# A change to a kernel

A Trainium2 kernel in raw Bass. Each change is traced through the code before it is run; then its result is given, and at the end why.

## The inputs

From the reference program:

~~~python
kernel_name = 'mk_adaln_ffn_d1_seqx_r4_66b874'
~~~

The reference program's inputs, by name, type and shape:

~~~text
x: float32 [4, 512, 512]
cond_2048: float32 [4, 512]
L0_cond_W_emb: float32 [512, 1024]
L0_cond_b_emb: float32 [1024]
L0_cond_g_norm: float32 [512]
L0_cond_W_qkv: float32 [512, 1536]
L0_cond_g_q: float32 [32]
L0_cond_g_k: float32 [32]
L0_cond_W_out: float32 [512, 512]
L0_ffn_ln1_w: float32 [512]
L0_ffn_ln2_w: float32 [512]
L0_ffn_kv_d_w: float32 [512, 128]
L0_ffn_q_d_w: float32 [512, 128]
L0_ffn_k_u_w: float32 [128, 256]
L0_ffn_v_u_w: float32 [128, 512]
L0_ffn_q_u_w: float32 [128, 256]
L0_ffn_rope_k_w: float32 [512, 256]
L0_ffn_rope_q_w: float32 [128, 256]
L0_ffn_o_w: float32 [512, 512]
L0_ffn_sh_gate: float32 [512, 256]
L0_ffn_sh_up: float32 [512, 256]
L0_ffn_sh_down: float32 [256, 512]
L0_ffn_r_gate: float32 [7, 512, 256]
L0_ffn_r_up: float32 [7, 512, 256]
L0_ffn_r_down: float32 [7, 256, 512]
L0_ffn_router_w: float32 [512, 7]
L0_ffn_router_b: float32 [7]
~~~

## The kernel

This version passes the check below. Parts that the changes do not touch are left out, as marked.

~~~python
from contextlib import ExitStack
import math
import numpy as np
import concourse.bass as bass
from concourse import mybir
F32 = mybir.dt.float32
F32R = mybir.dt.float32r
I32 = mybir.dt.int32
ALU = mybir.AluOpType
ACT = mybir.ActivationFunctionType
AX = mybir.AxisListType
P = 128
B, S, D = 4, 512, 512
NT, NC = S // P, D // P
H, DH = 16, 32
# ... lines 16 to 18 left out
NE, NR = 8, 7
NI = INNER // P
HPG, NG = P // DH, H * DH // P
SCALE = float(DH) ** -0.5
SCALING = 8.0
EPS_COND, EPS_FFN = 1e-6, 1e-5
NEG = -1e30
MAGIC = 0x5F3759DF
# ... lines 27 to 32 stand in the diff
LEAD = 2 * NT
LAG = 2
NX = 4
def phase(k):
    return 1 if k < B else 2
def before_heads(j):
    keys = [("square", j, t) for t in range(NT)] + [("norm", j, n) for n in range(4)]
    keys += [("scale", j, n) for n in range(2)] + [("x", j, c) for c in range(NC)]
    for n in range(2 * NT):
        keys += [("qk", j, n)] + ([("hsum", j, n - 1)] if n else [])
    keys += [("hsum", j, 2 * NT - 1)] + [("v", j, t) for t in range(NT)]
    keys += [("hnorm", j, n) for n in range(4)] + [("hscale", j, n) for n in range(3)]
    return keys + [("turn", j, g, c) for g in range(NG) for c in "kq"]
def beside_heads(k):
# ... lines 47 to 66 stand in the diff
                put(o + 18 + 2 * n, "router", i, n)
    if j < NB:
        for t in range(NT):
            put(1 + t, "square", j, t)
# ... lines 71 to 87 left out
    elif j < NB:
# ... lines 89 to 92 left out
        for n in range(2 * NT):
            put(19 + n, "qk", j, n)
            put(20 + n, "rope", j, n)
        for t in range(NT):
            put(28 + t, "v", j, t)
# ... lines 98 to 103 stand in the diff
    if k == B:
        for n in range(4):
            put(51 + n, "wo2", n)
    if k == NB - 1:
        for n in range(NC + NI):
            put(40 + n, "ws", n)
    return at
# ... lines 111 to 123 stand in the diff
    IN_ORDER += BESIDE[M_ // STEPS_H].get(M_ % STEPS_H, [])
# ... lines 125 to 131 stand in the diff
NSHARED = B * NT
NROUTED = (2 * B * S - NR) // P + NR
NTILES = NSHARED + NROUTED
EARLY = 12
ROUTED = range(EARLY, EARLY + NROUTED)
SPARE = P
# ... lines 138 to 141 left out
SMALL_AT, TILES_AT, TILES_SIZE = 1152, 8160, 24576
WEIGHTS_AT, SBUF_END = TILES_AT + TILES_SIZE, 229344
class Ring:
    def __init__(self, name, sem, banks, no=None):
# ... lines 146 to 150 left out
    def bank(self, m):
        return self.banks[self.item(m) % self.n]
    def wait_free(self, eng, m):
        m = self.item(m)
        if m >= self.n:
            eng.wait_ge(self.free[m % self.n], m // self.n)
    def wait_full(self, eng, m):
        m = self.item(m)
        eng.wait_ge(self.full[m % self.n], m // self.n + 1)
    def wait_read(self, eng, m):
        m = self.item(m)
        eng.wait_ge(self.free[m % self.n], m // self.n + 1)
    def filled(self, ins, m):
        ins.then_inc(self.full[self.item(m) % self.n], 1)
    def cleared(self, ins, m):
        ins.then_inc(self.free[self.item(m) % self.n], 1)
def build(nc, x_d, cond_d, wemb_d, bemb_d, gnorm_d, wqkv_d, gq_d, gk_d, wout_d, ln1_d, ln2_d, kvd_d,
          qd_d, ku_d, vu_d, qu_d, rk_d, rq_d, ow_d, gate_d, up_d, down_d, rw_d, rb_d, cos_d, sin_d,
          out_d):
    dram = lambda name, shape: nc.dram_tensor(name, shape, F32, kind="Internal").ap()
    x1_s = dram("x1_s", (B, P, NT, D))
    acc_s = dram("acc_s", (B * S + SPARE, D))
    x2_s = dram("x2_s", (B * S + SPARE, D))
    by_batch = lambda t: t[0:B * S].rearrange("(b t p) n -> b p t n", t=NT, p=P)
    split_s = dram("split_s", (NG, P, 4, S))
    with ExitStack() as ctx:
        sem = lambda name: ctx.enter_context(nc.semaphore(name))
        psum = ctx.enter_context(nc.psum_tensor("psum", [P, 8, 512], F32))
        at = lambda name, where, shape, dt=F32: nc.alloc_sbuf_tensor_at(name, shape, dt, offset=where)
# ... lines 180 to 186 left out
        small = Strip(SMALL_AT)
        ident, identr = small("ident", [P, P]), small("identr", [P, P], F32R)
# ... lines 189 to 191 left out
        mask = small("mask", [P, P], F32R)
        rope = small("rope", [P, 2, NT, RD])
        modall = small("modall", [P, B, 2 * NC])
        gqk = small("gqk", [P, 1])
# ... lines 196 to 202 stand in the diff
        row_of = small("row_of_slot", [P, NROUTED], I32)
        w_of = small("weight_of_slot", [P, NROUTED])
        expert_of = small("expert_of_tile", [P, NROUTED], I32)
        assert small.where <= TILES_AT
        heads_ = Strip(TILES_AT)
        qk = heads_("qk", [P, NT, 2 * D])
        probs = heads_("probs", [P, NX, S])
# ... lines 210 to 217 left out
        first = Strip(WEIGHTS_AT)
        w1h, w1l = first("w1_hi", [P, NC, 3 * D], F32R), first("w1_lo", [P, NC, 3 * D], F32R)
        w1_raw = at("w1_raw", first.where - 4 * NC * 3 * D, [P, NC, 3 * D])
        o1h, o1l = first("wout_hi", [P, NC, D], F32R), first("wout_lo", [P, NC, D], F32R)
        o1_raw = at("wout_raw", first.where - 4 * NC * D, [P, NC, D])
# ... lines 223 to 228 left out
        o2_raw = at("wo_raw", second.where - 4 * NC * D, [P, NC, D])
        res = second("res", [P, NT, D])
        ln2row = second("ln2_row", [P, D])
        assert second.where <= first.where
# ... lines 233 to 248 stand in the diff
        erh, erl = last_("routed_hi", [P, NR, NC + NI, 512], F32R), last_("routed_lo", [P, NR, NC + NI, 512], F32R)
        ew_size = 4 * (NC + NI) * 512
        er_lo_at = last_.where - NR * ew_size
        ew_raw = [at(f"expert{e}_raw", er_lo_at + e * ew_size, [P, NC + NI, 512]) for e in range(NR)]
# ... lines 253 to 275 left out
        c_ok, r_ok = sem("constants_ready"), sem("rounded_constants_ready")
        step = sem("dve_steps")
        vT, wemb_ld, mod_mm = sem("vectors_turned"), sem("w_emb_loaded"), sem("modulation_product")
        rw_ok, rw_hi, rw_lo = (sem(f"router_weights_{x}") for x in ("scaled", "hi", "lo"))
# ... lines 280 to 286 stand in the diff
        h_sq, h_n = sem("h_squares"), sem("h_normalized")
# ... lines 288 to 295 left out
        pv_mm = sem("pv_products")
        y1_st = sem("x1_stored")
        r_ld, acc_ok, acc_st, x2_st = sem("residuals_loaded"), sem("acc_ready"), sem("acc_stored"), sem("x2_rows_stored")
        lg_ok = sem("logits_ready")
        ring = Ring("ring", sem, (0, 1), RING_NO)
# ... lines 301 to 303 left out
        es_ld, es_hi, es_lo = (sem(f"shared_{x}") for x in ("loaded", "hi", "lo"))
# ... lines 305 to 315 left out
        XB, GB, HB, YB = (4, 5), (2, 3), 6, 7
        X2_SLOT, ROUTER_SLOT, UPTO_SLOT, COUNT_SLOT, TABLE_SLOT = 1, (2, 3), 4, 5, (6, 7)
# ... lines 318 to 327 stand in the diff
            return 2 * k + g // 2 + 1
        block = ctx.enter_context(nc.Block())
        @block.sync
        def _(sp):
# ... lines 332 to 342 left out
            def load_stack(k, g):
# ... lines 344 to 346 left out
                src = split_s[g].rearrange("(h p) c t -> p h c t", p=DH)
# ... lines 348 to 352 left out
            def load_x(j):
                if j:
                    ring.wait_full(sp, ("x", j - 1, NC - 1))
                if j < B:
                    src = x_d[j].rearrange("(t p) n -> p t n", p=P)
                else:
                    src = x1_s[j - B]
                    sp.wait_ge(y1_st, 16 * (j - B + 1))
                sp.dma_start(xt[:, :, :], src).then_inc(x_ld, 16)
            def store_x1(i):
                for t in (NT - 2, NT - 1):
                    ring.wait_read(sp, ("out", i, t))
# ... lines 365 to 372 stand in the diff
                sp.dma_start(yt[:, :, :], x_d[i - B].rearrange("(t p) n -> p t n", p=P)).then_inc(r_ld, 16)
                sp.dma_start(res[:, :, :], x1_s[i - B]).then_inc(r_ld, 16)
            def store_acc(i):
                sp.wait_ge(acc_ok, NT * (i - B + 1))
# ... lines 377 to 385 stand in the diff
                sp.dma_start(vrow[row:row + rows, :], src.rearrange("(c p) -> c p", p=P)).then_inc(v_ld, 16)
            for row, src in ((32, gq_d), (33, gk_d)):
                sp.dma_start(vrow[row:row + 1, :].rearrange("a (h d) -> a h d", d=DH),
                             src.rearrange("(a d) -> a d", a=1).unsqueeze(1).broadcast_to([1, HPG, DH])).then_inc(v_ld, 16)
# ... lines 390 to 397 left out
            sp.wait_ge(c_ok, CONSTANTS)
            for t_ in (acc_s, x2_s):
                sp.dma_start(t_[B * S:, :], oh[:, 0, :].bitcast(F32)).then_inc(spare_set, 16)
# ... lines 401 to 403 left out
                    load_stack(0, g)
# ... lines 405 to 411 stand in the diff
                    load_residuals(i)
                for m in range(STEPS_H):
# ... lines 414 to 417 left out
                    if j < NB and m == 49:
# ... lines 419 to 429 stand in the diff
                            store_split(*key[1:3])
                    if k == B - 2 and m == 43:
                        ring.wait_full(sp, ("v", B - 1, NT - 1))
                        fc = lambda w: w.rearrange("(c p) n -> p c n", p=P)
                        for to, width, src in ((0, 128, kvd_d), (128, 128, qd_d), (256, 256, rk_d)):
                            sp.dma_start(w2_raw[:, 0:2048].rearrange("p (c n) -> p c n", c=NC)[:, :, to:to + width],
                                         fc(src)).then_inc(w2_ld, 16)
# ... lines 437 to 499 left out
        def _(pe):
# ... lines 501 to 507 left out
            def turn(key, src):
                ring.wait_free(pe, key)
                for t in range(NT):
                    last = nc.tensor.transpose(psum[:, ring.bank(key), t * P:(t + 1) * P], src(t), ident[:, :])
                ring.filled(last, key)
# ... lines 513 to 524 left out
            def w2(at_, n):
# ... lines 526 to 530 left out
            def beside(key):
# ... lines 532 to 568 left out
                elif kind == "turn":
                    g, c = at_
                    if g == 0 and c == "k":
# ... lines 572 to 574 left out
                        else:
# ... lines 576 to 594 stand in the diff
                    product(key, o_tokens(t), [(wo[:, c, :], wl_[:, c, :]) for c in range(NC)])
                elif kind == "x2":
# ... lines 597 to 603 stand in the diff
                            ring.wait_read(pe, ("x2", j, c))
# ... lines 605 to 607 left out
                        last = three(psum[0:NE, ring.bank(key), :], [(rwh[:, c, :], rwl[:, c, :]) for c in range(NC)], chans())
                    else:
                        ring.wait_read(pe, ("router", j, 0))
                        ring.wait_free(pe, key)
                        for t in range(NT):
                            last = nc.tensor.transpose(psum[:, ring.bank(key), t * NE:(t + 1) * NE],
                                                       junk[0:NE, t * P:(t + 1) * P], ident[0:NE, 0:NE])
                    ring.filled(last, key)
            def scores(M):
# ... lines 617 to 624 left out
                bank = sq.bank(M)
                st = stack[0:XSTACK, h % NSTK]
                last = nc.tensor.matmul(psum[:, bank, 0:n], st[:, 0, t * P:(t + 1) * P], st[:, 1, 0:n],
                                        start=True, stop=not causal)
                if causal:
                    last = nc.tensor.matmul(psum[:, bank, t * P:n], mask[:, :], identr[:, :], start=False, stop=True)
                sq.filled(last, M)
            def turn_max(h):
# ... lines 633 to 636 left out
                for t in range(NT):
                    last = nc.tensor.transpose(psum[0:1, ring.bank(key), t * P:(t + 1) * P], nmax[:, h % 4, t:t + 1],
                                               ident[:, :])
                ring.filled(last, key)
            def scores_t(M):
# ... lines 642 to 647 left out
                lo = t * P if causal else 0
                bank = sk.bank(M)
                st = stack[0:XSTACK + 1, h % NSTK]
                last = nc.tensor.matmul(psum[:, bank, lo:S], st[:, 1, t * P:(t + 1) * P], st[:, 0, lo:S],
                                        start=True, stop=not causal)
                if causal:
                    last = nc.tensor.matmul(psum[:, bank, lo:lo + P], identr[:, :], mask[:, :], start=False, stop=True)
                sk.filled(last, M)
# ... lines 656 to 683 stand in the diff
                if key in RING_NO:
# ... lines 685 to 702 left out
            def tile_turn(i):
# ... lines 704 to 711 left out
                for c in range(NC):
                    last = nc.tensor.transpose(psum[:, XB[i % 2], c * P:(c + 1) * P], xg[:, i % 2, c * P:(c + 1) * P],
# ... lines 714 to 720 left out
            def gate_up(i, half):
# ... lines 722 to 736 left out
                for c in (2 * half, 2 * half + 1):
# ... lines 738 to 740 left out
                    last = nc.tensor.matmul(out, xth[:, q, c, :], weight(i, 1, c), start=False, stop=(c == NC - 1))
                if half == 1:
                    last.then_inc(g_mm, 1)
            def turn_h(i):
                q = i % 2
                pe.wait_ge(h_v, i + 1)
# ... lines 747 to 753 stand in the diff
                last.then_inc(h_mm, 1)
            def down(i):
                q = i % 2
                pe.wait_ge(h_lo, i + 1)
# ... lines 758 to 764 stand in the diff
                    nc.tensor.matmul(out, htl[:, q, n, :], weight(i, 0, NC + n), start=False, stop=False)
                    last = nc.tensor.matmul(out, hth[:, q, n, :], weight(i, 1, NC + n), start=False, stop=(n == NI - 1))
                last.then_inc(y_mm, 1)
            def routing(s):
# ... lines 769 to 785 left out
                elif s in TABLE_SLOT:
                    k = TABLE_SLOT.index(s)
                    pe.wait_ge(g_step, STEP_TABLE[k])
                    for j in range(B * NT):
                        last = nc.tensor.matmul(psum[:, 1, P:P + 2 * NROUTED], onehot[:, j, :],
                                                load[:, j].rearrange("p a n -> p (a n)"),
                                                start=(k == 0 and j == 0), stop=(k == 1 and j == B * NT - 1))
# ... lines 793 to 799 stand in the diff
            tile_turn(2)
# ... lines 801 to 811 left out
        def _(act):
            def copy(out, src):
                return nc.scalar.activation(out, src, ACT.Copy)
            def bank_of(key):
                ring.wait_full(act, key)
                return psum[:, ring.bank(key), :]
# ... lines 818 to 823 left out
            def beside(key):
                kind, j, *at_ = key
                if kind == "square":
# ... lines 827 to 832 left out
                    act.wait_ge(lg_ok, before(key, "router") // 2)
                    nc.scalar.activation(junk[:, :], xt[:, t, :], ACT.Square, accum_out=sst[:, t:t + 1]).then_inc(x_sq, 1)
                elif kind == "square2":
# ... lines 836 to 838 left out
                        act.wait_ge(h_n, NT * (j - B))
# ... lines 840 to 846 stand in the diff
                    if j < B:
# ... lines 848 to 857 left out
                elif kind == "qk":
# ... lines 859 to 862 left out
                    else:
                        bank = bank_of(key)
                        copy(qk[:, t, c * D:(c + 1) * D].rearrange("p (h d) -> p h d", d=DH)[:, :, 0:RD],
                             bank[:, 0:H * RD].rearrange("p (h d) -> p h d", d=RD)).then_inc(qk_ok, 1)
# ... lines 867 to 869 left out
                        ring.cleared(copy(rp[:, c, :], bank[:, H * RD:]), key)
                elif kind == "v":
# ... lines 872 to 879 stand in the diff
                        act.wait_ge(split_st, 16 * (NG * j + g))
# ... lines 881 to 884 left out
                elif kind == "turn_o":
# ... lines 886 to 898 stand in the diff
                    else:
                        act.wait_ge(w2_ld, 7 * 16)
                    copy(w2h[:, at_:at_ + width], w2_raw[:, at_:at_ + width]).then_inc(w2_hi, 1)
                elif kind == "wo2":
                    act.wait_ge(o2_ld, 32)
                    copy(o2h[:, n, :], o2_raw[:, n, :]).then_inc(o2_hi, 1)
# ... lines 905 to 909 left out
            copy(mask[:, :], vs[:, 0, 0:P]).then_inc(r_ok, 1)
# ... lines 911 to 913 left out
            for c in range(NC):
                act.wait_ge(w1_ld[c // 2], 32)
                copy(w1h[:, c, :], w1_raw[:, c, :]).then_inc(w1_hi, 1)
# ... lines 917 to 925 stand in the diff
            for M in range(NSTEPS):
                k, m = divmod(M, STEPS_H)
                sk.wait_full(act, M)
                if M >= NX:
# ... lines 930 to 942 stand in the diff
                    act.wait_ge(er_ld[n % 2], 48 * (n // 2))
                for at_, src in ((0, gate_d), (INNER, up_d)):
                    act.dma_start(ew_raw[e][:, 0:NC, at_:at_ + INNER],
                                  src[1 + e].rearrange("(c p) i -> p c i", p=P)).then_inc(er_ld[n % 2], 16)
# ... lines 947 to 970 left out
            load_expert(0)
# ... lines 972 to 978 stand in the diff
            act.wait_ge(x2_st, 16 * (B - 1))
# ... lines 980 to 1014 left out
        def _(pool):
            nc.gpsimd.memset(ident[:, :], 0.0).then_inc(c_ok, 1)
            nc.gpsimd.memset(vs[:, :, 0:P], 0.0).then_inc(c_ok, 1)
            nc.gpsimd.memset(ones[:, :], 1.0).then_inc(c_ok, 1)
            nc.gpsimd.memset(below[:, :], 1.0).then_inc(c_ok, 1)
            pool.wait_ge(c_ok, 4)
            nc.gpsimd.affine_select(out=ident[:, :], in_=ident[:, :], compare_op=ALU.not_equal, fill=1.0, base=0,
                                    pattern=[[-1, P]], channel_multiplier=1).then_inc(c_ok, 1)
            nc.gpsimd.affine_select(out=vs[:, 0, 0:P], in_=vs[:, 0, 0:P], compare_op=ALU.is_ge, fill=NEG, base=0,
                                    pattern=[[1, P]], channel_multiplier=-1).then_inc(c_ok, 1)
# ... lines 1025 to 1032 stand in the diff
            def lo_of_value(key, hi, out):
                n = VALUE_NO[key]
                pool.wait_ge(v_hi, n + 1)
                nc.gpsimd.tensor_tensor(out, vs[:, n % 2, :], hi.bitcast(F32), ALU.subtract).then_inc(v_lo, 1)
            def beside(key):
# ... lines 1038 to 1043 left out
                elif kind == "qk" and j < B:
# ... lines 1045 to 1050 left out
                    src = qk[:, t, c * D:(c + 1) * D]
# ... lines 1052 to 1058 left out
                elif kind == "rope":
# ... lines 1060 to 1064 left out
                    nc.gpsimd.tensor_tensor(
                        qk[:, t, c * D:(c + 1) * D].rearrange("p (h d) -> p h d", d=DH)[:, :, RD:DH],
                        r(0), r(1), ALU.add).then_inc(rot_add, 1)
                elif kind == "out" and j >= B:
                    t, = at_
# ... lines 1070 to 1079 stand in the diff
                                            w2h[:, at_:at_ + width].bitcast(F32), ALU.subtract).then_inc(w2_lo, 1)
                elif kind == "wo2":
                    pool.wait_ge(o2_hi, n + 1)
                    nc.gpsimd.tensor_tensor(o2l[:, n, :], o2_raw[:, n, :], o2h[:, n, :].bitcast(F32),
                                            ALU.subtract).then_inc(o2_lo, 1)
                else:
                    pool.wait_ge(es_hi, n + 1)
                    nc.gpsimd.tensor_tensor(esl[:, n, :], es_raw[:, n, :], esh[:, n, :].bitcast(F32),
                                            ALU.subtract).then_inc(es_lo, 1)
            for c in (1, 3):
                pool.wait_ge(w1_hi, c + 1)
                nc.gpsimd.tensor_tensor(w1l[:, c, :], w1_raw[:, c, :], w1h[:, c, :].bitcast(F32),
# ... lines 1092 to 1101 stand in the diff
            for t in range(NT):
                beside(("out", LAST, t))
# ... lines 1104 to 1140 left out
        def _(dve):
# ... lines 1142 to 1149 left out
            link = Chain(step)
# ... lines 1151 to 1178 left out
            def beside(key):
# ... lines 1180 to 1241 left out
                        lo_of(key, split[:, n, :], split[:, n + 1, :])
# ... lines 1243 to 1272 stand in the diff
                    if at_[0] == 0:
                        ring.cleared(V.tensor_copy(junk[0:NE, :], psum[0:NE, ring.bank(key), :]), key)
                    else:
                        V.tensor_tensor(logits[:, (j - B) * NT:(j - B + 1) * NT, :],
                                        psum[:, ring.bank(key), 0:NT * NE].rearrange("p (t e) -> p t e", e=NE),
                                        rb[:, :].unsqueeze(1).broadcast_to([P, NT, NE]), ALU.add).then_inc(lg_ok, 1)
                        dve.wait_ge(lg_ok, j - B + 1)
                        dve.sem_inc(ring.free[RING_NO[key] % 2], 1)
            def maximum(M):
                k, m = divmod(M, STEPS_H)
                t = m % NT
                sq.wait_full(dve, M)
# ... lines 1285 to 1300 stand in the diff
            link(V.memset(rwt[:, :, NR:NE], 0.0))
            link(V.memset(rb[:, NR:NE], 0.0))
# ... lines 1303 to 1308 left out
            for m in range(2 * NC):
                link(V.tensor_scalar(modall[:, :, m], psum[:, 3, m * B:(m + 1) * B], vcol[:, 16 + m:17 + m], None, ALU.add))
            for m in range(NC):
                link(V.tensor_scalar(modall[:, :, m], modall[:, :, m], 1.0, vcol[:, 24 + m:25 + m], ALU.add, ALU.mult))
            dve.wait_ge(r_ok, 2)
# ... lines 1314 to 1334 stand in the diff
                        if key[0] == "w2":
                            n = key[1]
                            if n < NC:
# ... lines 1338 to 1344 stand in the diff
                V.tensor_tensor(xtl[:, i % 2].rearrange("p c t -> p (c t)"), psum[:, XB[i % 2], :],
                                xth[:, i % 2].rearrange("p c t -> p (c t)").bitcast(F32), ALU.subtract).then_inc(x_lo, 1)
# ... lines 1347 to 1376 left out
            def choose():
# ... lines 1378 to 1404 left out
                for d in (1, 2, 4, 8):
                    src, at_ = counts[at_], 2 if at_ == 1 else 1
# ... lines 1407 to 1414 left out
            def place_slots():
# ... lines 1416 to 1421 left out
                for d in (1, 2, 4):
                    src, at_ = ends[at_], 2 if at_ == 1 else 1
# ... lines 1424 to 1450 left out
            def read_tables():
                dve.wait_ge(g_mm_r, 4)
                tok = psum[:, 1, P:P + NROUTED]
                glink(V.tensor_scalar(rtmp[:, :], tok, 0.0, spare1[:, 0:1], ALU.is_equal, ALU.mult))
                glink(V.tensor_tensor(rf[:, :], tok, rtmp[:, :], ALU.add))
                glink(V.tensor_scalar(row_of[:, :], rf[:, :], -1.0, None, ALU.add))
                glink(V.tensor_copy(w_of[:, :], psum[:, 1, P + NROUTED:P + 2 * NROUTED]))
# ... lines 1458 to 1464 stand in the diff
            for s in range(NTILES):
# ... lines 1466 to 1505 left out
    data = dict(inputs)
    for name in ("gate", "up", "down"):
        shared = np.asarray(inputs[f"L0_ffn_sh_{name}"])[None]
        data[name] = np.concatenate([shared, np.asarray(inputs[f"L0_ffn_r_{name}"])], axis=0)
# ... lines 1510 to 1521 left out
~~~

## The check

Each version is built for the chip and then run in the instruction-level simulator with its race detector on. The run must end, and the outputs must be finite and agree with the reference within bounds. A version can fail by a data race, a semaphore race, a deadlock, NaN or inf, wrong values, a read of memory that it has not written, or a refusal by the build. The simulator fills memory that was never written with NaN and refuses most reads of bytes that still belong to an earlier tile.

## Change 1, to the kernel above

~~~diff
--- before.py
+++ after.py
@@ -27,6 +27,9 @@
 XSTACK = 3 * DH
 NSTK = 8
 VW = DH + 1
+NPR = H // 2
+OW = 2 * VW
+STEPS_P = 2 * NT
 NB = 2 * B
 STEPS_H = H * NT
 NSTEPS = NB * STEPS_H
@@ -47,20 +50,19 @@
     i, j, at = k - 1, k + 1, {}
     def put(m, *key):
         at.setdefault(m, []).append(key)
-    if i >= 0:
-        for c in range(NC):
-            put(4 + c, "turn_o", i, c)
     late = j < NB and phase(j) == 2
     if i >= 0:
+        put(4, "back", i, NPR - 1)
+        put(6, "turn_o", i, NC - 1)
         for t in range(NT):
-            put((33 if late else 8) + 2 * t, "out", i, t)
+            put(9 + t, "out", i, t)
         if phase(i) == 2:
             o = 34 if late else 9
             for t in range(NT):
-                put(o + 2 * t, "square2", i, t)
-                put(o + 7 + t, "norm2", i, t)
+                put(10 + t, "square2", i, t)
+                put(15 + t, "norm2", i, t)
             for n in range(2):
-                put(o + 11 + n, "scale2", i, n)
+                put(19 + n, "scale2", i, n)
             for c in range(NC):
                 put(o + 13 + c, "x2", i, c)
             for n in range(2):
@@ -98,6 +100,13 @@
         for g in range(NG):
             for c in "kq":
                 put(32 + 4 * g, "turn", j, g, c)
+    for p in range(NPR - 1):
+        put(STEPS_P * p + 12, "back", k, p)
+        if p % 2:
+            put(STEPS_P * p + 14, "turn_o", k, p // 2)
+    if k == 0:
+        for n in range(NC):
+            put(2 + n, "wo1", n)
     if k == B - 2:
         for n in range(7):
             put(57 + n, "w2", n)
@@ -111,13 +120,13 @@
 FIRST = before_heads(0)
 BESIDE = [beside_heads(k) for k in range(NB)]
 LAST = NB - 1
-AFTER = [("turn_o", LAST, c) for c in range(NC)] + [("out", LAST, t) for t in range(NT)]
+AFTER = [("back", LAST, NPR - 1), ("turn_o", LAST, NC - 1)] + [("out", LAST, t) for t in range(NT)]
 AFTER += [("square2", LAST, t) for t in range(NT)] + [("x2", LAST, c) for c in range(NC)] + [("router", LAST, n) for n in range(2)]
 def max_turn(M):
     return M // NT + 1 if M % NT == 1 and M // NT + 1 < NB * H else None
-def head_done(M):
-    m = M - (NT - 1) - LAG - 1
-    return m // NT if m >= 0 and m % NT == 0 else None
+def pair_done(M):
+    m = M - (STEPS_P - 1) - LAG - 1
+    return m // STEPS_P if m >= 0 and m % STEPS_P == 0 else None
 IN_ORDER = list(FIRST) + [("max", 0)]
 for M_ in range(NSTEPS):
     IN_ORDER += [("max", max_turn(M_))] if max_turn(M_) else []
@@ -125,7 +134,7 @@
 IN_ORDER += AFTER
 def numbered(kinds):
     return {key: n for n, key in enumerate(x for x in IN_ORDER if kinds(x))}
-RING_NO = numbered(lambda x: x[0] in ("max", "x", "qk", "v", "turn", "kv_d", "q_d", "turn_o", "out", "x2", "router"))
+RING_NO = numbered(lambda x: x[0] in ("max", "x", "qk", "v", "turn", "kv_d", "q_d", "back", "turn_o", "out", "x2", "router"))
 VALUE_NO = numbered(lambda x: x[0] in ("x", "turn") and x[1] < B and x[-1] != "k")
 HI_NO = numbered(lambda x: x[0] in ("kv_d", "q_d", "turn_o", "x2") or x[0] in ("x", "turn") and x not in VALUE_NO)
 NV = len(VALUE_NO)
@@ -196,7 +205,7 @@
         sst, rst = small("sst", [P, NT]), small("rst", [P, 2, NT])
         sst2, rst2 = small("sst2", [P, NT]), small("rst2", [P, 2, NT])
         rsh = small("rsh", [P, 2, NT * 2 * H])
-        nmax, rden = small("nmax", [P, 4, NT]), small("rden", [P, 2, NT])
+        nmax, rden = small("nmax", [P, 4, NT]), small("rden", [P, 2, NT, 2])
         rwt = small("rwt", [P, NC, NE])
         rwh, rwl = small("rwh", [P, NC, NE], F32R), small("rwl", [P, NC, NE], F32R)
         rb = small("rb", [P, NE])
@@ -233,16 +242,18 @@
         rest = Strip(first.where)
         split = rest("split", [P, 4, S], F32R)
         xt = rest("xt", [P, NT, D])
-        vals = [rest(f"vals{n}", [P, NT, H * VW]) for n in range(2)]
+        vals = [rest(f"vals{n}", [P, NT, NPR, 3 * VW]) for n in range(2)]
         vs = rest("vs", [P, 2, S])
         stack = rest("stack", [P, NSTK, 2, S], F32R)
         oh, ol = rest("o_hi", [P, NC, S], F32R), rest("o_lo", [P, NC, S], F32R)
-        ots = [rest(f"ot{n}", [P, NT, D]) for n in range(2)]
+        oc = rest("o_chunk", [P, 2, NT, P])
+        ev = rest("o_pair", [P, 2, S])
         yt = rest("yt", [P, NT, D])
         xh, xl = rest("xh", [P, NC, S], F32R), rest("xl", [P, NC, S], F32R)
         junk = rest("junk", [P, S])
         ssh = rest("ssh", [P, NT, 2 * H])
         vrow = junk[:, 0:P]
+        wemb = at("w_emb", rest.where - 4 * (NT * 2 * H + S + 2 * NC * S), [P, NC, 2 * D])
         last_ = Strip(WEIGHTS_AT)
         esh, esl = last_("shared_hi", [P, NC + NI, 512], F32R), last_("shared_lo", [P, NC + NI, 512], F32R)
         es_raw = at("shared_raw", WEIGHTS_AT + 4 * (NC + NI) * 512, [P, NC + NI, 512])
@@ -280,7 +291,7 @@
         spare_set = sem("spare_rows_set")
         w1_ld = [sem(f"w1_loaded{c}") for c in range(2)]
         w1_hi, w1_lo = sem("w1_hi_ready"), sem("w1_lo_ready")
-        o1_ld, o1_hi, o1_lo = (sem(f"wout_{x}") for x in ("loaded", "hi_ready", "lo_ready"))
+        o1_ld, o1_id, o1_hi, o1_lo = (sem(f"wout_{x}") for x in ("loaded", "plus_identity", "hi_ready", "lo_ready"))
         w2_ld, w2_sc, w2_hi, w2_lo = (sem(f"w2_{x}") for x in ("loaded", "scaled", "hi_ready", "lo_ready"))
         o2_ld, o2_hi, o2_lo = (sem(f"wo_{x}") for x in ("loaded", "hi_ready", "lo_ready"))
         x_ld, x_sq, x_n = sem("x_loaded"), sem("x_squares"), sem("x_normalized")
@@ -318,10 +329,10 @@
         STEP_COUNTED, STEP_TABLE = 28, (50, 61)
         SPLIT = [(s, e, h) for e, at_ in zip(EXPERT_ORDER, ((0, 1), (1, 2), (3, 4), (5, 5), (6, 7), (8, 9), (10, 10)))
                  for h, s in enumerate(at_)]
-        HNORM_STEP = [16 + 24 * (j + 1) + (H * (j - 1) + 9 if j else 0) for j in range(B)]
-        CONSTANTS = 11
+        CONSTANTS = 13
         def before(key, kind):
             return sum(x[0] == kind for x in IN_ORDER[:IN_ORDER.index(key)])
+        HNORM_STEP = [16 + 24 * (j + 1) + before(("hnorm", j, 3), "back") for j in range(B)]
         W2_D, W2_KU, W2_Q, W2_VU = 0, 2048, 2304, 2816
         W2_CUT = [(n * 512, 512) for n in range(6)] + [(3072, 256)]
         def group_no(k, g):
@@ -365,8 +376,8 @@
                 sp.dma_start(x1_s[i], yt[:, :, :]).then_inc(y1_st, 16)
             def load_residuals(i):
                 if i > B:
-                    ring.wait_read(sp, ("out", i - 1, NT - 1))
-                    ring.wait_read(sp, ("out", i - 1, NT - 2))
+                    ring.wait_full(sp, ("x2", i - 1, NC - 1))
+                    sp.wait_ge(x2_st, 16 * (i - B))
                     sp.wait_ge(acc_st, 16 * (i - B))
                 else:
                     sp.wait_ge(y1_st, 16 * B)
@@ -377,9 +388,9 @@
                 sp.dma_start(by_batch(acc_s)[i - B], yt[:, :, :]).then_inc(acc_st, 16)
             def store_x2(i):
                 sp.wait_ge(h_n, NT * (i - B + 1))
-                sp.dma_start(by_batch(x2_s)[i - B], ots[i % 2][:, :, :]).then_inc(x2_st, 16)
-            for n, t_ in enumerate((ots[0], yt)):
-                sp.dma_start(t_[:, :, :].rearrange("p a n -> p (a n)").rearrange("p (k n) -> p k n", k=2),
+                sp.dma_start(by_batch(x2_s)[i - B], res[:, :, :]).then_inc(x2_st, 16)
+            for n in range(2):
+                sp.dma_start(wemb[:, 2 * n:2 * n + 2, :],
                              wemb_d.rearrange("(k p) n -> p k n", p=P)[:, 2 * n:2 * n + 2]).then_inc(wemb_ld, 16)
             sp.dma_start(vrow[0:16, :], cond_d.rearrange("b (c p) -> (b c) p", p=P)).then_inc(v_ld, 16)
             for row, rows, src in ((16, 8, bemb_d), (24, 4, gnorm_d), (28, 4, ln1_d)):
@@ -405,7 +416,6 @@
             load_x(1)
             for k in range(NB):
                 i, j = k - 1, k + 1
-                late = j < NB and phase(j) == 2
                 if k:
                     load_stack(k, 1)
                 if i >= B:
@@ -419,11 +429,11 @@
                         load_stack(j, 0)
                     if 1 < j < NB and m == 0:
                         load_x(j)
-                    if i >= 0 and phase(i) == 1 and m == (41 if late else 16):
+                    if i >= 0 and phase(i) == 1 and m == 15:
                         store_x1(i)
-                    if i >= 0 and phase(i) == 2 and m == (41 if late else 16):
+                    if i >= 0 and phase(i) == 2 and m == 16:
                         store_acc(i)
-                    if i >= 0 and phase(i) == 2 and m == (47 if late else 22):
+                    if i >= 0 and phase(i) == 2 and m == 24:
                         store_x2(i)
                     for key in BESIDE[k].get(m, ()):
                         if key[0] == "turn" and key[3] == "q":
@@ -576,19 +586,26 @@
                             pe.wait_ge(rot_add, 2 * NT * (j - B + 1))
                     col = (D if c == "k" else 0) + g * P
                     turn(key, lambda t: qk[:, t, col:col + P])
+                elif kind == "back":
+                    p, = at_
+                    o.wait_read(pe, NPR * j + p)
+                    ring.wait_free(pe, key)
+                    for t in range(NT):
+                        last = nc.tensor.transpose(psum[:, ring.bank(key), t * P:t * P + OW],
+                                                   ev[0:OW, p % 2, t * P:(t + 1) * P], ident[0:OW, 0:OW])
+                    ring.filled(last, key)
                 elif kind == "turn_o":
                     c, = at_
-                    if c == 0:
-                        for h in (H - 2, H - 1):
-                            o.wait_read(pe, H * j + h)
-                    turn(key, lambda t: ots[j % 2][:, t, c * P:(c + 1) * P])
+                    for p in (2 * c, 2 * c + 1):
+                        ring.wait_read(pe, ("back", j, p))
+                    turn(key, lambda t: oc[:, c % 2, t, :])
                 elif kind == "out":
                     t, = at_
                     if t == 0:
                         for c in (NC - 2, NC - 1):
                             ring.wait_read(pe, ("turn_o", j, c))
                         if j == 0:
-                            pe.wait_ge(o1_lo, 2)
+                            pe.wait_ge(o1_lo, NC)
                         if j == B:
                             pe.wait_ge(o2_lo, NC)
                     wo, wl_ = (o1h, o1l) if j < B else (o2h, o2l)
@@ -597,7 +614,7 @@
                     c, = at_
                     if c == 0:
                         pe.wait_ge(h_n, NT * (j - B + 1))
-                    turn(key, lambda t: ots[j % 2][:, t, c * P:(c + 1) * P])
+                    turn(key, lambda t: res[:, t, c * P:(c + 1) * P])
                 elif kind == "router":
                     if at_[0] == 0:
                         for c in (NC - 2, NC - 1):
@@ -656,28 +673,25 @@
             def pv(M):
                 k, m = divmod(M, STEPS_H)
                 h, t = divmod(m, NT)
-                if t == 0:
-                    o.wait_free(pe, M // NT)
+                p, a = divmod(h, 2)
+                first, final = m % STEPS_P == 0, m % STEPS_P == STEPS_P - 1
+                if first:
+                    o.wait_free(pe, M // STEPS_P)
                 if m == 0:
                     for n in (NT - 2, NT - 1):
                         ring.wait_read(pe, ("v", k, n))
                 sk.wait_read(pe, M)
-                for q in range(t if phase(k) == 2 else 0, NT):
-                    last = nc.tensor.matmul(psum[:, o.bank(M // NT), q * P:q * P + VW],
-                                            probs[:, M % NX, q * P:(q + 1) * P], vals[k % 2][:, t, h * VW:(h + 1) * VW],
-                                            start=(t == 0 and q == 0), stop=(t == NT - 1 and q == NT - 1),
-                                            skip_group_check=True)
-                last.then_inc(pv_mm, 1)
+                lo = t * P if phase(k) == 2 else 0
+                nc.tensor.matmul(psum[0:OW, o.bank(M // STEPS_P), lo:S], vals[k % 2][:, t, p, a * VW:a * VW + OW],
+                                 probs[:, M % NX, lo:S], start=first, stop=final, skip_group_check=True).then_inc(pv_mm, 1)
             pe.wait_ge(c_ok, CONSTANTS)
             pe.wait_ge(v_ld, 6 * 16)
             nc.tensor.transpose(psum[:, 2, 0:34], vrow[0:34, :], ident[0:34, 0:34]).then_inc(vT, 1)
             pe.wait_ge(step, 1)
             pe.wait_ge(wemb_ld, 32)
-            wemb = [t_[:, :, :].rearrange("p a n -> p (a n)")[:, c * 2 * D:(c + 1) * 2 * D]
-                    for t_ in (ots[0], yt) for c in range(2)]
             for m in range(2 * NC):
                 for c in range(NC):
-                    last = nc.tensor.matmul(psum[:, 3, m * B:(m + 1) * B], wemb[c][:, m * P:(m + 1) * P],
+                    last = nc.tensor.matmul(psum[:, 3, m * B:(m + 1) * B], wemb[:, c, m * P:(m + 1) * P],
                                             vcol[:, c:16:4], start=(c == 0), stop=(c == NC - 1))
             last.then_inc(mod_mm, 1)
             for key in FIRST:
@@ -747,7 +761,7 @@
                 if i >= 2:
                     pe.wait_ge(h_lo, i - 1)
                 elif i == 0:
-                    o.wait_read(pe, NB * H - 2)
+                    o.wait_read(pe, NB * NPR - 2)
                 for n in range(NI):
                     last = nc.tensor.transpose(psum[:, HB, (q * NI + n) * P:(q * NI + n + 1) * P],
                                                hv[:, q, n * P:(n + 1) * P], ident[:, :])
@@ -758,7 +772,7 @@
                 if i:
                     pe.wait_ge(y_out, i)
                 else:
-                    o.wait_read(pe, NB * H - 1)
+                    o.wait_read(pe, NB * NPR - 1)
                 for n in range(NI):
                     out = psum[:, YB, :]
                     nc.tensor.matmul(out, hth[:, q, n, :], weight(i, 0, NC + n), start=(n == 0), stop=False)
@@ -793,7 +807,7 @@
                     last.then_inc(g_mm_r, 1)
             tile_turn(0)
             tile_turn(1)
-            for key in AFTER[:NC + NT]:
+            for key in AFTER[:2 + NT]:
                 beside(key)
             gate_up(0, 0)
             gate_up(0, 1)
@@ -840,7 +854,7 @@
                     act.wait_ge(h_sq, NT * (j - B) + t)
                     act.wait_ge(x_sq, before(key, "square"))
                     act.wait_ge(lg_ok, j - B)
-                    nc.scalar.activation(junk[:, :], ots[j % 2][:, t, :], ACT.Square,
+                    nc.scalar.activation(junk[:, :], res[:, t, :], ACT.Square,
                                          accum_out=sst2[:, t:t + 1]).then_inc(h_sq, 1)
                 elif kind == "x":
                     c, = at_
@@ -872,8 +886,8 @@
                     t, = at_
                     if j >= 2:
                         act.wait_ge(pv_mm, STEPS_H * (j - 1))
-                    ring.cleared(copy(vals[j % 2][:, t, :].rearrange("p (h d) -> p h d", d=VW)[:, :, 0:DH],
-                                      bank_of(key).rearrange("p (h d) -> p h d", d=DH)), key)
+                    ring.cleared(copy(vals[j % 2][:, t].rearrange("p r (a d) -> p r a d", d=VW)[:, :, 0:3:2, 0:DH],
+                                      bank_of(key).rearrange("p (r a d) -> p r a d", a=2, d=DH)), key)
                 elif kind == "turn":
                     g, c = at_
                     if c == "k" and NG * j + g:
@@ -886,13 +900,23 @@
                     c, = at_
                     if j == 0 and c == 0:
                         act.wait_ge(spare_set, 32)
+                    if j and c == 0:
+                        ring.wait_full(act, ("out", j - 1, NT - 1))
                     hi_of(key, oh[:, c, :])
             def max_row(h):
                 key = ("max", h)
                 ring.cleared(copy(stack[XSTACK:XSTACK + 1, h % H % NSTK, 0, :], bank_of(key)[0:1, :]), key)
+            def pair_out(p):
+                act.wait_ge(pv_mm, STEPS_P * (p + 1))
+                if p >= 2:
+                    ring.wait_full(act, ("back", *divmod(p - 2, NPR)))
+                o.cleared(copy(ev[0:OW, p % 2, :], psum[0:OW, o.bank(p), :]), p)
             def weights(key):
                 kind, n = key
-                if kind == "w2":
+                if kind == "wo1":
+                    act.wait_ge(o1_id, n + 1)
+                    copy(o1h[:, n, :], o1_raw[:, n, :]).then_inc(o1_hi, 1)
+                elif kind == "w2":
                     at_, width = W2_CUT[n]
                     if n < NC:
                         act.wait_ge(w2_sc, n + 1)
@@ -917,9 +941,6 @@
             for key in FIRST[NT:]:
                 beside(key)
                 if key == ("x", 0, NC - 1):
-                    act.wait_ge(o1_ld, 16)
-                    for n in range(2):
-                        copy(o1h[:, 2 * n:2 * n + 2, :], o1_raw[:, 2 * n:2 * n + 2, :]).then_inc(o1_hi, 1)
                     act.wait_ge(rw_ok, 1)
                     copy(rwh[:, :, :], rwt[:, :, :]).then_inc(rw_hi, 1)
             max_row(0)
@@ -930,13 +951,16 @@
                     act.wait_ge(pv_mm, M - NX + 1)
                 lo = m % NT * P if phase(k) == 2 else 0
                 sk.cleared(nc.scalar.activation(probs[:, M % NX, lo:S], psum[:, sk.bank(M), lo:S], ACT.Exp, scale=SCALE), M)
+                if pair_done(M) is not None:
+                    pair_out(pair_done(M))
                 if M % NT == 2 and M // NT + 1 < NB * H:
                     max_row(M // NT + 1)
                 for key in BESIDE[k].get(m, ()):
-                    if key[0] in ("w2", "wo2", "ws"):
+                    if key[0] in ("wo1", "w2", "wo2", "ws"):
                         weights(key)
                     else:
                         beside(key)
+            pair_out(NB * NPR - 1)
             def load_expert(n):
                 e = EXPERT_ORDER[n]
                 if n >= 2:
@@ -972,7 +996,7 @@
             load_expert(1)
             hi_of_x(0)
             hi_of_x(1)
-            for key in AFTER[:NC]:
+            for key in AFTER[:2]:
                 beside(key)
             for t in range(NT):
                 beside(("square2", LAST, t))
@@ -1025,8 +1049,11 @@
             nc.gpsimd.affine_select(out=below[:, :], in_=below[:, :], compare_op=ALU.is_ge, fill=0.0, base=-1,
                                     pattern=[[1, P]], channel_multiplier=-1).then_inc(c_ok, 1)
             for n in range(2):
-                nc.gpsimd.memset(vals[n][:, :, :], 1.0).then_inc(c_ok, 1)
+                nc.gpsimd.memset(vals[n][:, :, :, :], 1.0).then_inc(c_ok, 1)
             nc.gpsimd.memset(oh[:, 0, :].bitcast(F32), 0.0).then_inc(c_ok, 1)
+            pool.wait_ge(c_ok, CONSTANTS - 3)
+            for n in range(2):
+                nc.gpsimd.memset(vals[n][:, :, :, VW:2 * VW], 0.0).then_inc(c_ok, 1)
             pool.wait_ge(c_ok, CONSTANTS - 1)
             nc.gpsimd.memset(stack[XSTACK:XSTACK + 1, :, 1, :].bitcast(F32), 1.0).then_inc(c_ok, 1)
             pool.wait_ge(c_ok, CONSTANTS)
@@ -1070,10 +1097,14 @@
                     if t == 0:
                         pool.wait_ge(r_ld, 32 * (j - B + 1))
                     ring.wait_read(pool, key)
-                    nc.gpsimd.tensor_tensor(yt[:, t, :], yt[:, t, :], ots[j % 2][:, t, :], ALU.add).then_inc(acc_ok, 1)
+                    nc.gpsimd.tensor_tensor(yt[:, t, :], yt[:, t, :], res[:, t, :], ALU.add).then_inc(acc_ok, 1)
             def weights(key):
                 kind, n = key
-                if kind == "w2":
+                if kind == "wo1":
+                    pool.wait_ge(o1_hi, n + 1)
+                    nc.gpsimd.tensor_tensor(o1l[:, n, :], o1_raw[:, n, :], o1h[:, n, :].bitcast(F32),
+                                            ALU.subtract).then_inc(o1_lo, 1)
+                elif kind == "w2":
                     at_, width = W2_CUT[n]
                     pool.wait_ge(w2_hi, n + 1)
                     nc.gpsimd.tensor_tensor(w2l[:, at_:at_ + width], w2_raw[:, at_:at_ + width],
@@ -1092,10 +1123,14 @@
                                         ALU.subtract).then_inc(w1_lo, 1)
             for key in FIRST:
                 beside(key)
+            pool.wait_ge(o1_ld, 16)
+            for n in range(NC):
+                d = o1_raw[:, n, n * P:(n + 1) * P]
+                nc.gpsimd.tensor_tensor(d, d, ident[:, :], ALU.add).then_inc(o1_id, 1)
             for k in range(NB):
                 for m in range(STEPS_H):
                     for key in BESIDE[k].get(m, ()):
-                        if key[0] in ("w2", "wo2", "ws"):
+                        if key[0] in ("wo1", "w2", "wo2", "ws"):
                             weights(key)
                         else:
                             beside(key)
@@ -1243,30 +1278,38 @@
                 elif kind == "turn_o":
                     c, = at_
                     lo_of(key, oh[:, c, :], ol[:, c, :])
+                elif kind == "back":
+                    p, = at_
+                    ring.wait_full(dve, key)
+                    src = psum[:, ring.bank(key), :].rearrange("p (t x) -> p t x", x=P)[:, :, 0:OW]
+                    src = src.rearrange("p t (a d) -> p t a d", d=VW)
+                    r = rden[:, p % 2]
+                    link(V.reciprocal(r, src[:, :, :, DH]))
+                    to = oc[:, p // 2 % 2, :, p % 2 * 2 * DH:(p % 2 + 1) * 2 * DH].rearrange("p t (a d) -> p t a d", d=DH)
+                    ring.cleared(V.tensor_tensor(to, src[:, :, :, 0:DH], r.unsqueeze(3).broadcast_to([P, NT, 2, DH]),
+                                                 ALU.mult), key)
                 elif kind == "out":
                     t, = at_
-                    ot = ots[j % 2]
                     ring.wait_full(dve, key)
                     if j < B:
                         if t == 0:
                             dve.wait_ge(y1_st, 16 * j)
-                        ring.cleared(V.tensor_tensor(yt[:, t, :], psum[:, ring.bank(key), :], ot[:, t, :], ALU.add), key)
+                        ring.cleared(V.tensor_copy(yt[:, t, :], psum[:, ring.bank(key), :]), key)
                     else:
                         if t == 0:
                             dve.wait_ge(r_ld, 32 * (j - B + 1))
-                        ring.cleared(V.tensor_tensor(ot[:, t, :], psum[:, ring.bank(key), :], res[:, t, :], ALU.add), key)
+                        ring.cleared(V.tensor_tensor(res[:, t, :], psum[:, ring.bank(key), :], res[:, t, :], ALU.add), key)
                 elif kind == "norm2":
                     k, = at_
                     if k == 0:
                         dve.wait_ge(h_sq, NT * (j - B + 1))
                     rsqrt_part(k, sst2[:, :], rst2[:, 0, :], rst2[:, 1, :], 1.0 / D, EPS_FFN)
                 elif kind == "scale2":
-                    ot = ots[j % 2]
                     dve.wait_ge(acc_ok, NT * (j - B + 1))
                     if j == B:
                         dve.wait_ge(o2_ld, 32)
                     for t in (2 * at_[0], 2 * at_[0] + 1):
-                        V.scalar_tensor_tensor(out=ot[:, t, :], in0=ot[:, t, :], scalar=rst2[:, 0, t:t + 1], in1=ln2row[:, :],
+                        V.scalar_tensor_tensor(out=res[:, t, :], in0=res[:, t, :], scalar=rst2[:, 0, t:t + 1], in1=ln2row[:, :],
                                                op0=ALU.mult, op1=ALU.mult).then_inc(h_n, 1)
                 elif kind == "router":
                     ring.wait_full(dve, key)
@@ -1285,16 +1328,6 @@
                 n = (t + 1) * P if phase(k) == 2 else S
                 h = M // NT
                 sq.cleared(V.tensor_reduce(nmax[:, h % 4, t:t + 1], psum[:, sq.bank(M), 0:n], AX.X, ALU.max, negate=True), M)
-            def output(h):
-                k, m = divmod(h, H)
-                dve.wait_ge(pv_mm, NT * (h + 1))
-                src = psum[:, o.bank(h), :].rearrange("p (t d) -> p t d", d=P)
-                r = rden[:, h % 2, :]
-                link(V.reciprocal(r, src[:, :, DH]))
-                if m == 0 and k > B + 1:
-                    dve.wait_ge(x2_st, 16 * (k - 1 - B))
-                o.cleared(V.tensor_tensor(ots[k % 2][:, :, m * DH:(m + 1) * DH], src[:, :, 0:DH],
-                                          r.unsqueeze(2).broadcast_to([P, NT, DH]), ALU.mult), h)
             dve.wait_ge(vT, 1)
             link(V.tensor_copy(vcol[:, 0:34], psum[:, 2, 0:34]))
             link(V.tensor_tensor(gqk[:, :], vcol[:, 32:33], vcol[:, 33:34], ALU.mult))
@@ -1314,21 +1347,15 @@
             for key in FIRST[2 * NT + 2:]:
                 beside(key)
                 if key == ("x", 0, NC - 1):
-                    for n in range(2):
-                        dve.wait_ge(o1_hi, n + 1)
-                        V.tensor_tensor(o1l[:, 2 * n:2 * n + 2, :], o1_raw[:, 2 * n:2 * n + 2, :],
-                                        o1h[:, 2 * n:2 * n + 2, :].bitcast(F32), ALU.subtract).then_inc(o1_lo, 1)
                     dve.wait_ge(v2_ld, 64)
                     dve.sem_inc(rw_ok, 1)
                     dve.wait_ge(rw_hi, 1)
                     V.tensor_tensor(rwl[:, :, :], rwt[:, :, :], rwh[:, :, :].bitcast(F32), ALU.subtract).then_inc(rw_lo, 1)
             for M in range(LEAD):
                 maximum(M)
-            for M in range(NSTEPS + LAG + 1):
+            for M in range(NSTEPS):
                 if M + LEAD < NSTEPS:
                     maximum(M + LEAD)
-                if head_done(M) is not None:
-                    output(head_done(M))
                 if M < NSTEPS:
                     k, m = divmod(M, STEPS_H)
                     for key in BESIDE[k].get(m, ()):
@@ -1338,7 +1365,7 @@
                                 dve.wait_ge(w2_ld, 7 * 16)
                                 w = w2_raw[:, n * 512:(n + 1) * 512]
                                 V.tensor_scalar(w, w, vcol[:, 28 + n:29 + n], None, ALU.mult).then_inc(w2_sc, 1)
-                        elif key[0] not in ("wo2", "ws"):
+                        elif key[0] not in ("wo1", "wo2", "ws"):
                             beside(key)
             def lo_of_x(i):
                 dve.wait_ge(x_hi, i + 1)
@@ -1458,7 +1485,7 @@
                 dve.sem_inc(routed, 1)
             lo_of_x(0)
             lo_of_x(1)
-            for key in AFTER[:NC + NT]:
+            for key in AFTER[:2 + NT]:
                 beside(key)
             hidden(0)
             lo_of_x(2)
~~~

### Trace

1. Hunks in order.
- Constants NPR=8, OW=66, STEPS_P=8.
- Schedule: `back` and `turn_o` are spread over the heads. `out` moves to 9+t, `square2`/`norm2`/`scale2` to 10/15/19, and `wo1` is added at k=0.
- `pair_done` replaces `head_done`, and RING_NO gains `back`.
- `rden` is [P,2,NT,2] and `vals` is [P,NT,8,99]. `ots` is removed, `oc` and `ev` added, and `wemb` laid over existing bytes.
- Semaphore `o1_id` is new, CONSTANTS is 13, and HNORM_STEP is counted.
- SP: residual waits change, `store_x2` now reads `res`, and step numbers move.
- PE: `back`, `turn_o` from `oc`, `x2` from `res`, a transposed `pv`, and `wemb`.
- ACT: `square2` on `res`, a strided `vals` copy, `pair_out`, `wo1`.
- Pool: zero memsets, acc add from `res`, identity add, `wo1` low part.
- DVE: `back`, `out`, `scale2` on `res`. `output` and the `o1l` work are removed.

2. Constants. The memsets and affine selects give 4+3, the two `vals` memsets 9, `oh` 10. The new wait is CONSTANTS-3 = 10, the two zero memsets give 12, the next wait is 12, and the stack memset gives 13. The counts agree.

3. `pv`. A slot holds Va|1 in columns 0..32, zeros in 33..65 and Vb|1 in 66..98. For a=0 columns 0:66 are [Va,0]; for a=1 columns 33:99 are [0,Vb]. Output partitions 0..32 and 33..65 are therefore the two heads. `start=first` falls only on t=0 of a=0, with lo=0 in both phases, so the whole bank is overwritten once and all later matmuls add. The ones columns survive, since the copy writes `0:3:2, 0:DH`. The values are right.

4. `pair_out`. `pair_done(M)` gives pair 0 at M=10, and pv(7) is issued around PE step 9. `back` 0 is at m=12. Pair 7 is copied at M=66, which is k=1, m=2, and `back` 7 is at m=4. Pair 62 comes at M=506, and pair 63 after the loop with `pv_mm` 512. Can `ev` be overwritten early? For p>=2, `ring.wait_full(act, ("back", ...p-2))` holds it, and that `back` sits at 8p-4, before 8p+10. There is no cycle.

5. `oc`. `turn_o` c waits for `back` 2c and 2c+1 to be read out of PSUM. `back` 2c+4 rewrites the same half at 16c+44, while `turn_o` c is issued at 16c+22. DVE's `wait_full` on that `back` comes behind the earlier transposes, and the Trainium skill's TensorE page says matmuls complete in program order. `turn_o` 3 at m=6 precedes the rewrite at m=28 of the next head group. Every `oc` column is written before it is read.

6. `oh`. `turn_o` 0 at m=22 would overwrite chunk 0 of the previous batch. `ring.wait_full(act, ("out", j - 1, NT - 1))` closes this, and DVE's `ol` follows the ACT high part.

7. `wemb` starts at rest.where minus 4*(128+512+4096), which is exactly `xh`, and its 4096 floats fill `xh` and `xl`. The first `xh` write follows a ring-full for ("x",0,c), issued by PE after all modulation matmuls. Those reads are finished.

8. Space. `first.where` is 32736+65536 = 98272. `rest` adds 8192+8192+25344+4096+32768+16384+4096+4096+8192+16384+2048+512 = 130304, ending at 228576, below 229344. The `small` strip grows by 32 bytes; its total cannot be formed, as some entries are left out.

9. Identity. Pool waits for `o1_ld` 16 and adds `ident` on each diagonal block. ACT waits for `o1_id` n+1, Pool's low part for `o1_hi` n+1, and PE for `o1_lo` 4. So o(W+I) equals the old product plus o. The count for HNORM_STEP matches one link per `back`.

10. `res` in the steady state. `load_residuals(i)` overwrites it after ("x2",i-1,3) is full and `x2_st` reaches 16*(i-B), then `acc_st`. `scale2` waits for `acc_ok`, so Pool has read `res` before it is scaled in place. `o2` is loaded by k=4, before `scale2` at k=5, m=19. Batches up to the next to last are ordered.

11. `res` for LAST. Which bytes is it on? NC+NI = 6, as INNER is 256 (two halves of a 512-wide row). `second` holds w2 high and low (2*3328*4 = 26624, reaching 59360 from WEIGHTS_AT), kq high and low and `rp` to 69600, wo high and low to 85984, `res` 85984..94176, and `ln2row` to 96224. `last_` holds shared high and low to 57312, then `erh` with 12288 per expert. `erh[0]` is 57312..69600, `erh[1]` 69600..81888, `erh[2]` 81888..94176. `erh[2]` covers `res`. The old `ots` was outside this area.

12. When is `erh[2]` written? `SPLIT` places EXPERT_ORDER[0] at steps 0,1 and EXPERT_ORDER[1] at 1,2. EXPERT_ORDER is not printed. `load_expert(0)` and `load_expert(1)` are issued before ACT handles the LAST `turn_o`, so their raw areas must not touch `oh`, `ol`, `yt` or `xh`. With raw areas at 143328+12288e, expert 0 (143328..155616) and expert 1 (155616..167904) qualify. Expert 2 reaches 180192, inside `oh`, and the others hit `ol`, `yt` or `xh`/`xl`. So the first two are 0 and 1, and expert 2 is third at the earliest, split at step 3 or later. Its high part takes all of `res`.

13. Who still reads `res` then? PE's x2 transposes are at X2_SLOT=1, ordered through the ring. `store_x2(LAST)` now reads `res[:, :, :]` by DMA after `h_n` 16, and `x2_st` = 64 proves the read done. The printed ACT wait is `act.wait_ge(x2_st, 16 * (B - 1))` = 48, which covers the first three stores only. `ring.wait_full` on x2 says nothing about a DMA. Before the change the last `res` readers were `out` instructions, so no split needed 64. The split code itself is left out; no printed line orders it behind that store.

14. Other tail overlays: `ew_raw[4]` at 192480..204768 now covers `oc`, `ev` and part of `yt`. `oc` and `ev` are dead after the LAST `turn_o`, so nothing new is exposed there.

15. Weighing: attention arithmetic, counts and rings hold. The place left open is `res` of the last batch, in bytes that expert 2's high part takes at step 3 or later, while the store DMA may still read it. The forecast is a data race there, with some doubt from the omitted split code.

Verdict before the run: it fails with a data race (chance of passing: 42 in 100).

### Result

The version passed the check. It also gave the right result on a Trainium2 chip.

## Why change 1 passed

A near version failed with a data race:

~~~text
RaceCondition: Serialization hazard (Pool instruction with Q7 core 6 writing SBUF partitions 96-111 then Pool instruction with Q7 core 0 writing SBUF partitions 96-111): the earlier instruction is Pool instruction #17 and engine Pool is only synchronized with Pool instructions through #15 when the current instruction issues; two Q7 cores both reading, or both writing, the same 16 SBUF partitions at the same time can corrupt data and hang the Pool engine (seen on trn2 hardware). Make the Pool engine wait for the earlier instruction's completion before it issues the current one.
Earlier instruction:
[cut]
~~~

From that version to this one:

~~~diff
--- before.py
+++ after.py
@@ -1055,4 +1055,5 @@
             for n in range(2):
                 nc.gpsimd.memset(vals[n][:, :, :, VW:2 * VW], 0.0).then_inc(c_ok, 1)
+            pool.wait_ge(c_ok, CONSTANTS - 1)
             nc.gpsimd.memset(stack[XSTACK:XSTACK + 1, :, 1, :].bitcast(F32), 1.0).then_inc(c_ok, 1)
             pool.wait_ge(c_ok, CONSTANTS)
~~~

The place that could most easily have broken is Pool's setup. The change adds `nc.gpsimd.memset(vals[n][:, :, :, VW:2 * VW], 0.0)` for two buffers. The next Pool memset is `stack[XSTACK:XSTACK + 1, :, 1, :]`, which starts at partition 96, since `XSTACK = 3 * DH` and DH is 32.

By the settled rule, cores are counted from the operand's start partition. Core 6 therefore writes partitions 96-111 of a full `vals` memset, while core 0 handles partition 96 of the `stack` memset. The addresses differ, but the message forbids two cores writing the same 16 partitions at once. The Trainium skill's GPSIMD page adds that consecutive Pool instructions are no barrier between cores.

The line that orders them is `pool.wait_ge(c_ok, CONSTANTS - 1)`. Four memsets, three selects, two `vals` fills and `oh` give 10; the two zero fills give 12, and CONSTANTS - 1 is 12. Without this line the near version failed: Pool was synchronized only through #15 when the current instruction issued. Instruction #17 is likely the second zero memset, and the current one likely the `stack` memset. The wait at `CONSTANTS - 3` covers only the first ten increments. Raising CONSTANTS from 11 to 13 keeps the later wait exact. This version passed the simulator and, separately, gave the right result on the chip.

The trace in hindsight. Step 15 went wrong. Step 13 read `act.wait_ge(x2_st, 16 * (B - 1))`, correctly 48, and step 15 turned "no printed line orders it behind that store" into a race. Step 15 leaned, with some doubt, on the split of expert 2 having no other wait. Step 11 found an address overlap only: what was printed showed neither the instruction that writes `erh[2]` nor that instruction's waits, so it supported an open question and not a forecast of a data race. Step 15 carried that unsupported race into the verdict. The run shows no such race in the passing version; which line orders the pair cannot be named from what is printed.

Step 12 also leaned on a guess. It deduced that the first two experts are 0 and 1 from which raw areas would be safe, although `EXPERT_ORDER` is not printed.

Step 2 recounted `c_ok` correctly but stopped at "The counts agree". It never asked which Q7 cores write which partitions. `stack[XSTACK:XSTACK + 1` beside `vals[n][:, :, :, VW:2 * VW]` shows the differing start partitions, and `CONSTANTS - 1` between them shows the closing wait. That was the place worth naming.

To carry over. When Pool memsets are added beside one that starts at another partition, map each operand's cores from its start partition and check that a wait whose value includes the last added increment, or an explicit drain, stands between them. An address overlap alone, with the writer's waits unseen, does not establish a race.
